# A change to a kernel

A Trainium2 kernel in raw Bass. Each change is traced through the code before it is run; then its result is given, and at the end why.

## The inputs

From the reference program:

~~~python
kernel_name = 'mk_decoder_postln_d2_seqx_r4_7dc2b3'
~~~

The reference program's inputs, by name, type and shape:

~~~text
x: float32 [8, 256, 512]
ctx_1024: float32 [8, 256, 256]
mask_BxS2_bf1: bool [8, 256]
L0_attn_wq: float32 [512, 512]
L0_attn_wk: float32 [512, 512]
L0_attn_wv: float32 [512, 512]
L0_attn_wo: float32 [512, 512]
L0_xattn_Wq: float32 [512, 512]
L0_xattn_bq: float32 [512]
L0_xattn_Wk: float32 [256, 512]
L0_xattn_bk: float32 [512]
L0_xattn_Wv: float32 [256, 512]
L0_xattn_bv: float32 [512]
L0_xattn_Wkv_dca: float32 [256, 1024]
L0_xattn_bkv_dca: float32 [1024]
L0_xattn_qn_w: float32 [32]
L0_xattn_qn_b: float32 [32]
L0_xattn_kn_w: float32 [32]
L0_xattn_kn_b: float32 [32]
L0_xattn_kn_dca_w: float32 [32]
L0_xattn_kn_dca_b: float32 [32]
L0_xattn_Wo: float32 [512, 512]
L0_xattn_bo: float32 [512]
L0_ffn_W_g: float32 [2048, 512]
L0_ffn_W_u: float32 [2048, 512]
L0_ffn_W_d: float32 [512, 2048]
L1_attn_Wq: float32 [512, 2048]
L1_attn_bq: float32 [2048]
L1_attn_Wk: float32 [512, 128]
L1_attn_bk: float32 [128]
L1_attn_Wv: float32 [512, 128]
L1_attn_bv: float32 [128]
L1_attn_Wo: float32 [2048, 512]
L1_attn_bo: float32 [512]
L1_xattn_Wq: float32 [512, 2048]
L1_xattn_Wk: float32 [256, 1024]
L1_xattn_Wv: float32 [256, 1024]
L1_xattn_Wo: float32 [2048, 512]
L1_ffn_w_fc: float32 [2048, 512]
L1_ffn_w_proj: float32 [512, 2048]
~~~

## The kernel

This version passes the check below. Parts that the changes do not touch are left out, as marked.

~~~python
from contextlib import ExitStack
import numpy as np
import concourse.bass as bass
from concourse import mybir
F32 = mybir.dt.float32
F32R = mybir.dt.float32r
BF16 = mybir.dt.bfloat16
I32 = mybir.dt.int32
U8 = mybir.dt.uint8
ALU = mybir.AluOpType
ACT = mybir.ActivationFunctionType
AX = mybir.AxisListType
RED = bass.bass_isa.ReduceOp
P = 128
B, S, D = 8, 256, 512
KD = D // P
QT = S // P
C = 256
KC = C // P
BANK = 512
# ... lines 21 to 26 left out
    def plus(self, d):
        return Batch(self.c + d, self.i, self.pairs)
# ... lines 29 to 37 left out
    def affine(self, values, waited=True):
# ... lines 39 to 44 left out
    def columns(self, scale, shift, size):
        at = (scale * (self.c % B) + shift) * size
        if self.i is None:
            return slice(at, at + size)
        return bass.ds(self.i * (2 * scale * size) + at, size)
class Plan:
    def __init__(self, prologue, first, middle, last, epilogue, events, rings, turns=1):
        self.firsts, self.lasts = (first, last) if turns > 1 else ([first], [last])
        self.prologue, self.middle, self.epilogue = prologue, middle, epilogue
# ... lines 54 to 58 left out
        self.count = {e: {} for e in events}
        self.place = {r: {} for r in rings}
        self.before = {r: {} for r in rings}
        self.buffer = {r: {} for r in rings}
        total = {e: 0 for e in events}
        for b, jobs in self.slots:
# ... lines 65 to 86 left out
    def done(self, event, batch, kind, *args):
        got = [self.count[event].get((kind, m, *args)) for m in batch.members]
        if all(g is None for g in got):
            return None
        assert None not in got, (event, kind, args, got)
        return batch.affine(got)
    def start(self, event, batch, weight, kind, *args, waited=True):
        return batch.affine([self.count[event][(kind, m, *args)] - weight for m in batch.members], waited)
    def buf(self, ring, batch, kind, *args):
        got = {self.buffer[ring][(kind, m, *args)] for m in batch.members}
        assert len(got) == 1, (ring, kind, args)
        return got.pop()
    def freed(self, ring, event, batch, kind, *args, of=None):
        keys = [self.before[ring][(kind, m, *args)] for m in batch.members]
        if keys[0] is None and batch.i is None:
            return None
        if of is not None:
            keys = [None if k is None else of(k) for k in keys]
        got = [0 if k is None else self.count[event][k] for k in keys]
        value = batch.affine(got)
        return None if isinstance(value, int) and value == 0 else value
    def walk(self, eng, do):
        for job in self.prologue:
            do(job, Batch(job[1]))
        pairs = (B - 2) // 2
        for turn, (first, last) in enumerate(zip(self.firsts, self.lasts)):
# ... lines 113 to 120 left out
        for job in self.epilogue:
            do(job, Batch(B * len(self.firsts) - 1 + job[1]))
def nonzero(value):
    return not isinstance(value, int) or value > 0
def passes(hi_lo_a, hi_lo_b):
    (ah, al), (bh, bl) = hi_lo_a, hi_lo_b
    return [(ah, bh), (ah, bl), (al, bh)]
def split_high(eng, out, in_, scale=1.0):
    return eng.activation(out, in_, ACT.Copy, scale=scale)
def split_low(eng, out, in_, high, scale=1.0):
    if scale == 1.0:
        return eng.tensor_tensor(out, in_, high.bitcast(F32), ALU.subtract)
    return eng.scalar_tensor_tensor(out, in_, scale, high.bitcast(F32), ALU.mult, ALU.subtract)
def inverse_root_column(eng, linked, n, half, root, tmp):
    eng.tensor_scalar(root.bitcast(I32), half.bitcast(I32), -0.5, RSQRT_SEED, ALU.mult, ALU.add).then_inc(linked, 1)
    for step in range(3):
        eng.wait_ge(linked, n + 2 * step + 1)
        eng.tensor_scalar(tmp, root, root, half, ALU.mult, ALU.mult).then_inc(linked, 1)
        eng.wait_ge(linked, n + 2 * step + 2)
        eng.scalar_tensor_tensor(root, tmp, 1.5, root, ALU.subtract, ALU.mult).then_inc(linked, 1)
    eng.wait_ge(linked, n + COLUMN_ROOT_STEPS)
COLUMN_ROOT_STEPS = 7
def norm_statistics(eng, linked, n, y, st, eps):
    eng.bn_stats(st[:, 0:6], y).then_inc(linked, 1)
    eng.wait_ge(linked, n + 1)
    eng.tensor_copy(st[:, 11:12], st[:, 0:1])
    eng.bn_aggr(st[:, 6:8], st[:, 0:6]).then_inc(linked, 1)
    eng.wait_ge(linked, n + 2)
    eng.tensor_scalar(st[:, 8:9], st[:, 7:8], eps, 0.5, ALU.add, ALU.mult).then_inc(linked, 1)
    eng.wait_ge(linked, n + 3)
    return eng.tensor_scalar(st[:, 9:10].bitcast(I32), st[:, 8:9].bitcast(I32), -0.5, POSITIVE_SEED, ALU.mult, ALU.add)
def newton_root(eng, rooting, n, half, root, tmp, three_halves):
    for step in range(3):
        if step:
            eng.wait_ge(rooting, n + 4 * step)
        eng.tensor_tensor(tmp, root, half, ALU.mult).then_inc(rooting, 1)
        eng.wait_ge(rooting, n + 4 * step + 1)
        eng.tensor_tensor(tmp, tmp, root, ALU.mult).then_inc(rooting, 1)
        eng.wait_ge(rooting, n + 4 * step + 2)
        eng.tensor_tensor(tmp, three_halves, tmp, ALU.subtract).then_inc(rooting, 1)
        eng.wait_ge(rooting, n + 4 * step + 3)
        ins = eng.tensor_tensor(root, root, tmp, ALU.mult)
        if step < 2:
            ins.then_inc(rooting, 1)
    return ins
STATISTICS_STEPS, POOL_ROOT_STEPS = 3, 11
def norm_root(eng, rooting, n, st, three_halves):
    return newton_root(eng, rooting, n, st[:, 8:9], st[:, 9:10], st[:, 10:11], three_halves)
def norm_apply(eng, y, out, st):
    return eng.tensor_scalar(out, y, st[:, 6:7], st[:, 9:10], ALU.subtract, ALU.mult)
def add_head(eng, out, probs, values):
    for kt, (high, low) in enumerate(probs):
        eng.matmul(out, high, values[:, kt, :, :], start=kt == 0, stop=False, skip_group_check=True)
        ins = eng.matmul(out[:, 0:32], low, values[:, kt, 0, :], start=False, stop=kt == len(probs) - 1,
                         skip_group_check=True)
    return ins
def add_columns(eng, out, sums):
    return eng.tensor_reduce(out, sums.rearrange("p h (n d) -> p h d n", n=2), AX.X, ALU.add)
def score_bank(u, r):
    return (4 * u + r) % 3 if 4 * u + r < 15 else 1
def step_lists(number, lags, batch_jobs, front):
    def step(s, prev, nxt):
        def of_heads(kind, t):
            if 0 <= t < number:
                return [(kind, 0, *divmod(t, 4))]
            return [(kind, -1, *divmod(t + number, 4))] if t < 0 and prev else []
        own = [(k[0], 0, *k[1:]) for k in batch_jobs.get(s, ())]
        if prev and s < number:
            own += [(k[0], -1, *k[1:]) for k in batch_jobs.get(s + number, ())]
        jobs = [job for kind, lag in lags[:-1] for job in of_heads(kind, s - lag)]
        jobs += [(k[0], 1, *k[1:]) for k in front.get(s, ()) if nxt]
        return jobs + [j for j in own if j[0] != "norm"] + of_heads(lags[-1][0], s - lags[-1][1]) + [j for j in own if j[0] == "norm"]
    def slot(prev, nxt):
        return [job for s in range(number) for job in step(s, prev, nxt)]
    tail = [job for s in range(number, max(batch_jobs) + 1) for job in step(s, False, False)]
    prologue = [(k[0], 0, *k[1:]) for s in sorted(front) for k in front[s]]
    return prologue, slot(False, True), slot(True, True), slot(True, False), tail
def prepare_transposed(nc, g, name, w, sources, behind):
    loaded = [g.sem(f"{name}_w{n}_loaded") for n in range(len(sources))]
    turned, high, low = g.sem(name + "_w_turned"), g.sem(name + "_w_high"), g.sem(name + "_w_low")
    tiles = [(n, it) for n in range(len(sources)) for it in range(KD)]
    with nc.sbuf_tensor(name + "_raw", [P, len(sources), KD, D], F32) as raw, nc.Block() as block:
        @block.sync
        def _(eng):
            for n, src in enumerate(sources):
                eng.dma_start(raw[:, n, :, :], src.rearrange("(o p) i -> p o i", p=P)).then_inc(loaded[n], 16)
            for place, source, semaphore in behind:
                eng.dma_start(place, source).then_inc(semaphore, 16)
        @block.tensor
        def _(eng):
            for k, (n, it) in enumerate(tiles):
                if it == 0:
                    eng.wait_ge(loaded[n], 16)
                if k >= g.NR:
                    eng.wait_ge(low, k - g.NR + 1)
                for ot in range(KD):
                    ins = eng.transpose(g.R[:, k % g.NR, ot * P:(ot + 1) * P],
                                        raw[:, n, ot, it * P:(it + 1) * P], g.ident[:, :])
                ins.then_inc(turned, 1)
        @block.scalar
        def _(eng):
            for k, (n, it) in enumerate(tiles):
                eng.wait_ge(turned, k + 1)
                split_high(eng, w[n][0][:, it, :], g.R[:, k % g.NR, :]).then_inc(high, 1)
        @block.vector
        def _(eng):
# ... lines 227 to 254 stand in the diff
        def pair(name, shape):
            return sb(name + "_hi", shape, F32R), sb(name + "_lo", shape, F32R)
        w_q, w_k, w_v, w_o = w = [pair(n, [P, KD, D]) for n in ("wq", "wk", "wv", "wo")]
        x_loaded = g.sem("x_loaded")
        halves_of_x = [(g.x[:, h * n * D:(h + 1) * n * D].rearrange("p (t d) -> p t d", d=D),
                        x[h * B // 2:(h + 1) * B // 2].rearrange("b (t p) d -> p (b t) d", p=P), x_loaded)
# ... lines 261 to 285 stand in the diff
                kind, a = job[0], job[2:]
                if kind in ring:
                    bank = g.R[:, plan.buf("R", b, kind, *a), :]
                    if (count := plan.freed("R", "low", b, kind, *a)) is not None:
                        eng.wait_ge(low, count)
                if kind == "xt":
                    eng.wait_ge(copied, plan.done("copied", b, "xload"))
                    for kt in range(KD):
                        ins = eng.transpose(bank[:, kt * P:(kt + 1) * P], xs[:, a[0], kt * P:(kt + 1) * P],
                                            g.ident[:, :])
                    ins.then_inc(full, 1)
                if kind in ("q", "k"):
                    eng.wait_ge(low, plan.done("low", b, "xt", 1))
                    wt = w_q if kind == "q" else w_k
                    for j in range(2):
                        m = 2 * a[0] + j
                        steps = [(wh[:, kt, m * P:(m + 1) * P], xh[:, kt, :])
                                 for kt in range(KD) for wh, xh in passes(wt, xT)]
                        for n, (lhs, rhs) in enumerate(steps):
                            ins = eng.matmul(bank[:, j * S:(j + 1) * S], lhs, rhs,
# ... lines 306 to 412 stand in the diff
        def _(eng):
# ... lines 414 to 469 stand in the diff
                                    g.x[:, b.columns(1, 0, QT * D)]).then_inc(copied, 1)
            plan.walk(eng, do)
def sum_products(eng, out, steps, start=True, stop=True):
    for n, (lhs, rhs) in enumerate(steps):
        ins = eng.matmul(out, lhs, rhs, start=start and n == 0, stop=stop and n == len(steps) - 1)
    return ins
def prepare_natural(nc, g, name, loads, centred, splits, prefetched=None, behind=((), ())):
    ready, high, low = [g.sem(f"{name}_w_{n}") for n in ("centred", "high", "low")]
    loaded = prefetched or g.sem(name + "_w_loaded")
    later_loads, later_splits = behind
    loaded_later = g.sem(name + "_w_loaded_later") if later_loads else None
    widest = max([v.shape[1] for v in centred], default=1)
    with nc.sbuf_tensor(name + "_means", [P, widest], F32) as means, nc.Block() as block:
        @block.sync
        def _(eng):
            for raw, source in [] if prefetched else loads:
                eng.dma_start(raw, source).then_inc(loaded, 16)
            for raw, source in later_loads:
                eng.dma_start(raw, source).then_inc(loaded_later, 16)
        @block.vector
        def _(eng):
            eng.wait_ge(loaded, 16 * len(loads))
            for c, v in enumerate(centred):
                p, blocks, width = v.shape
                m = means[0:p, 0:blocks]
                eng.tensor_reduce(m, v, AX.X, ALU.add).then_inc(ready, 1)
                eng.wait_ge(ready, 3 * c + 1)
                eng.tensor_scalar(m, m, -1.0 / width, None, ALU.mult).then_inc(ready, 1)
                eng.wait_ge(ready, 3 * c + 2)
                eng.tensor_tensor(v, v, m.unsqueeze(2).to_broadcast([p, blocks, width]), ALU.add).then_inc(ready, 1)
                eng.wait_ge(ready, 3 * c + 3)
            for n, (raw, hi, lo) in enumerate([*splits, *later_splits]):
                if n == len(splits):
                    eng.wait_ge(loaded_later, 16 * len(later_loads))
                eng.wait_ge(high, n + 1)
                split_low(eng, lo, raw, hi).then_inc(low, 1)
        @block.scalar
        def _(eng):
# ... lines 508 to 510 left out
            for raw, hi, lo in splits:
                split_high(eng, hi, raw).then_inc(high, 1)
            if later_loads:
                eng.wait_ge(loaded_later, 16 * len(later_loads))
            for raw, hi, lo in later_splits:
                split_high(eng, hi, raw).then_inc(high, 1)
def cross_attention_0(nc, g, ctx, a):
    H, HD, NDCA = 16, 32, 16
    MAIN = S - NDCA
    MT = MAIN - P
    SCALE = float(HD) ** -0.5
    EPS = 1e-6
    GR = 2
    NU = QT * GR
    NT, NP = 4, 8
    NS = 4 * NU
    lags = [("score", 0), ("max", 1), ("exp", 1), ("pt", 8), ("av", 10)]
# ... lines 528 to 533 left out
    front = {0: [("load",), ("copy", 0), ("yt",)], 2: [("k", 0)], 3: [("xt", 0), ("copy", 1)], 4: [("kn", 0)], 5: [("k", 1)],
             6: [("kt", 0)], 7: [("kn", 1), ("xt", 1)], 8: [("kt", 1)], 10: [("q", 0)], 11: [("q", 1)], 12: [("qn", 0)],
             13: [("qt", 0), ("qn", 1)], 14: [("v", 0)], 15: [("v", 1)]}
    prologue, first, middle, last, tail = step_lists(NS, lags, batch_jobs, front)
    ring = ("xt", "yt", "q", "k", "v", "qt", "kt", "pt", "at", "out")
    halves = ("xt", "yt", "v", "qt", "kt", "pt", "at")
    roots = {"q": POOL_ROOT_STEPS, "k": POOL_ROOT_STEPS, "out": POOL_ROOT_STEPS}
    plan = Plan(
        prologue, first, middle, last, tail,
        events={"full": dict.fromkeys(ring, 1), "high": dict.fromkeys(halves, 1), "low": dict.fromkeys(ring, 1),
# ... lines 544 to 549 left out
        rings={"R": (g.NR, ring), "S": (3, {"score": score_bank}), "T": (NT, {"pt": lambda u, r: 4 * u + r})})
    with ExitStack() as mem:
        def sb(name, shape, dt=F32):
            return mem.enter_context(nc.sbuf_tensor("x0_" + name, shape, dt))
        def pair(name, shape):
            return sb(name + "_hi", shape, F32R), sb(name + "_lo", shape, F32R)
        w_q, w_o = pair("wq", [P, KD, D]), pair("wo", [P, KD, D])
        w_k, w_v, w_dk, w_dv = (pair(n, [P, KC, D]) for n in ("wk", "wv", "wdk", "wdv"))
        NB = 6
        bias = sb("bias", [2 * NB, D], F32R)
# ... lines 560 to 566 left out
        with ExitStack() as raws:
            def raw(name, shape):
                return raws.enter_context(nc.sbuf_tensor("x0_raw_" + name, shape, F32))
# ... lines 570 to 591 left out
            rows = [raws.enter_context(nc.sbuf_tensor(f"x0_bias_half{i}", [1, NB, D], F32R)) for i in range(2)]
# ... lines 593 to 602 left out
            filled, scaled, stacked = g.sem("x0_constants"), g.sem("x0_norms_scaled"), g.sem("x0_bias_stacked")
            with nc.Block() as block:
                @block.sync
                def _(eng):
                    for n in range(NB):
                        for half in range(2):
                            eng.dma_start(bias[2 * n + half:2 * n + half + 1, :].bitcast(F32),
                                          rows[half][:, n, :].bitcast(F32)).then_inc(stacked, 16)
                    eng.wait_ge(stacked, 16 * 2 * NB)
                @block.gpsimd
                def _(eng):
# ... lines 614 to 616 left out
                    for name, places in regions.items():
                        for n, c0, c1 in places:
                            part = select[name][:, c0:c1]
                            eng.memset(part.bitcast(F32), 1.0).then_inc(filled, 1)
# ... lines 621 to 628 left out
                def _(eng):
                    eng.tensor_scalar(norms_q[:, :], norms[:, 0:2], SCALE, None, ALU.mult).then_inc(scaled, 1)
        xs, ys = sb("xs", [P, D]), sb("ys", [P, QT, C])
        xT = pair("xT", [P, KD, S])
        qT, kT = pair("qT", [P, KD, S]), [pair(f"kT{i}", [P, KD, S]) for i in range(2)]
        V = [sb(f"V{i}", [P, QT, H, 2, HD], F32R) for i in range(2)]
        probs = sb("probs", [P, NP, 2, S])
        probsT = [pair(f"probsT{i}", [P, BANK]) for i in range(NT)]
        nmax = sb("nmax", [P, NU, 4, 2])
        total = sb("total", [P, 2, QT, GR, 4, 2])
# ... lines 639 to 644 left out
        att = sb("att", [P, H, HD])
        attT = pair("attT", [P, KD, P])
        st = [sb(f"st{t}", [P, 12]) for t in range(QT)]
        rden = sb("rden", [P, H])
        full, high, low = g.sem("x0_bank_full"), g.sem("x0_high_split"), g.sem("x0_bank_done")
        scored, maxed, exped = g.sem("x0_scores_ready"), g.sem("x0_max_ready"), g.sem("x0_probs_ready")
        added, normed = g.sem("x0_heads_added"), g.sem("x0_heads_ready")
        copied, loaded, linked = g.sem("x0_x_copied"), g.sem("x0_ctx_loaded"), g.sem("x0_link")
        squared, affined = g.sem("x0_squares_ready"), g.sem("x0_affine_ready")
        gathered, rooting, rooted = g.sem("x0_variance_ready"), g.sem("x0_root_steps"), g.sem("x0_root_ready")
# ... lines 655 to 665 left out
            def do(job, b):
                if job[0] == "load":
                    if (count := plan.done("full", b.plus(-1), "yt")) is not None:
                        eng.wait_ge(full, count)
                    src = ctx.rearrange("b (t p) c -> p b t c", p=P)[:, b.columns(1, 0, 1)]
                    eng.dma_start(ys[:, :, :], src.rearrange("p b t c -> p (b t) c")).then_inc(loaded, 16)
# ... lines 672 to 921 left out
                    eng.tensor_tensor(x_tile, g.R[:, plan.buf("R", b, "out", qt), :], x_tile, ALU.add).then_inc(low, 1)
# ... lines 923 to 932 left out
def prepare_signs(nc, g, w_gate, w_up, w_down, gateT, upT, downT):
    NBUF = 3
    HT = 4 * KD
# ... lines 936 to 938 left out
    turned, copied = g.sem("f0_w_turned"), g.sem("f0_w_copied")
    with ExitStack() as mem:
        raw = [mem.enter_context(nc.sbuf_tensor(f"f0_raw{i}", [P, 4 * D], F32)) for i in range(NBUF)]
# ... lines 942 to 995 left out
def ternary_ffn_0(nc, g, w_gate, w_up, w_down, prefetch):
    HT = 4 * KD
    LAG = 3
    NP = 4
    def slot(prev, nxt):
        jobs = []
# ... lines 1002 to 1019 left out
    ring = ("up", "qt")
    frees = ("hid", "qt")
    ROUND_STEPS = 6
    plan = Plan(
        [("ln", 0, 0), ("ln", 0, 1), ("round", 0, 0), ("round", 0, 1), ("qt", 0, 0), ("qt", 0, 1)],
        slot(False, True), slot(True, True), slot(True, False),
        [("fin", 0, 0), ("fin", 0, 1), ("apply", 0, 0), ("apply", 0, 1)],
        events={"full": dict.fromkeys(ring, 1), "free": dict.fromkeys(frees, 1), "quant": {"round": 1},
                "turned": {"qt": 1}, "z": {"up": 1}, "silu": {"up": 1}, "high": {"hid": 1}, "low": {"hid": 1},
# ... lines 1029 to 1032 left out
        rings={"R": (4, ring), "H": (NP, {"hid": lambda m: m}), "Z": (2, {"up": lambda m: m})})
    def hid_of(key):
        return ("hid", *key[1:]) if key[0] == "up" else key
    with ExitStack() as mem:
        def sb(name, shape, dt=F32):
            return mem.enter_context(nc.sbuf_tensor("f0_" + name, shape, dt))
# ... lines 1039 to 1054 left out
        st = {n: [sb(f"st_{n}{t}", [P, 12]) for t in range(QT)] for n in ("ln", "fin")}
        full, free, quantised = g.sem("f0_bank_full"), g.sem("f0_bank_free"), g.sem("f0_x_rounded")
        turned, zed, silued = g.sem("f0_x_turned"), g.sem("f0_gate_scaled"), g.sem("f0_gate_ready")
        high, low, downed = g.sem("f0_high_split"), g.sem("f0_low_split"), g.sem("f0_down_added")
        summed, linked, filled = g.sem("f0_sum_ready"), g.sem("f0_link"), g.sem("f0_ones_filled")
        gathered, rooting, rooted = g.sem("f0_variance_ready"), g.sem("f0_root_steps"), g.sem("f0_root_ready")
# ... lines 1061 to 1181 left out
                    eng.tensor_tensor(z[zb][:, :], g.R[:, plan.buf("R", b, "up", m), 0:S], invb[b.parity][:, :],
                                      ALU.mult).then_inc(zed, 1)
# ... lines 1184 to 1189 left out
                    eng.tensor_tensor(hid[buf][:, :], act[zb][:, :], g.R[:, plan.buf("R", b, "up", m), S:2 * S],
                                      ALU.mult).then_inc(free, 1)
# ... lines 1192 to 1199 left out
                    eng.tensor_copy(st["fin"][t][:, 11:12], g.three_halves[:, :])
                    norm_statistics(eng, linked, n, x_tile, st["fin"][t], 1e-5).then_inc(gathered, 1)
# ... lines 1202 to 1205 left out
                    norm_apply(eng, x_tile, x_tile, st["fin"][t]).then_inc(linked, 1)
# ... lines 1207 to 1210 left out
def raw_weights_1(nc, g, mem, wk, bk, wv, bv, wo, bo):
    def raw(name, shape):
        return mem.enter_context(nc.sbuf_tensor("a1_raw_" + name, shape, F32))
# ... lines 1214 to 1221 left out
def self_attention_1(nc, g, w, prefetch):
    NHEADS, HD = 16, 128
    SCALE = 1.0 / HD
    def slot(prev, nxt):
        p, n = (lambda *j: [j] if prev else []), (lambda *j: [j] if nxt else [])
        return (n("load", 1) + [("score", 0), ("max", 0)] + n("xt", 1, 0) + p("av", -1) + n("xt", 1, 1) + [("exp", 0)]
                + p("out", -1, 0) + n("kq", 1) + p("out", -1, 1) + [("scale", 0)] + n("v", 1) + p("fin", -1, 0)
                + [("pt", 0)] + p("fin", -1, 1))
    ring = ("xt", "kq", "v", "pt", "av", "out")
    halves = ("xt", "kq", "v", "pt", "av")
    plan = Plan(
        [("load", 0), ("xt", 0, 0), ("xt", 0, 1), ("kq", 0), ("v", 0)], slot(False, True), slot(True, True),
        slot(True, False), [("av", 0), ("out", 0, 0), ("out", 0, 1), ("fin", 0, 0), ("fin", 0, 1)],
        events={"full": dict.fromkeys(ring, 1), "high": dict.fromkeys(halves, 1), "low": dict.fromkeys(ring, 1),
                "score": {"score": 1}, "max": {"max": 1}, "exp": {"exp": 1}, "scaled": {"scale": 1},
                "copied": {"load": 1}, "link": {"max": 1, "scale": 1, "out": STATISTICS_STEPS, "fin": 1},
                "stats": {"out": 1}, "rooting": {"out": POOL_ROOT_STEPS}, "root": {"out": 1}},
        rings={"R": (4, ring)})
    with ExitStack() as mem:
        def sb(name, shape, dt=F32):
            return mem.enter_context(nc.sbuf_tensor("a1_" + name, shape, dt))
        def pair(name, shape):
            return sb(name + "_hi", shape, F32R), sb(name + "_lo", shape, F32R)
        w_k, w_v, w_o = pair("wk", [P, KD, HD]), pair("wv", [P, KD, HD]), pair("wo", [P, D])
# ... lines 1246 to 1264 left out
        xT = pair("xT", [P, KD, S])
        kqT = [pair(f"kqT{i}", [P, 2, S]) for i in range(2)]
        V = [pair(f"V{i}", [P, QT, HD]) for i in range(2)]
        probs = [sb(f"probs{i}", [P, QT, S]) for i in range(2)]
        pT = pair("pT", [P, QT, S])
        oT = pair("oT", [P, S])
        nmax = sb("nmax", [P, QT])
        total = sb("total", [P, QT])
        st = [sb(f"st{t}", [P, 12]) for t in range(QT)]
        full, high, low = g.sem("a1_bank_full"), g.sem("a1_high_split"), g.sem("a1_bank_done")
        scored, maxed, exped = g.sem("a1_scores_ready"), g.sem("a1_max_ready"), g.sem("a1_exp_ready")
        scaled, copied, linked = g.sem("a1_probs_ready"), g.sem("a1_x_copied"), g.sem("a1_link")
        gathered, rooting, rooted = g.sem("a1_variance_ready"), g.sem("a1_root_steps"), g.sem("a1_root_ready")
# ... lines 1278 to 1284 left out
            def do(job, b):
                if job[0] == "out":
                    eng.wait_ge(gathered, plan.done("stats", b, "out", job[2]))
                    norm_root(eng, rooting, plan.start("rooting", b, POOL_ROOT_STEPS, "out", job[2], waited=False),
                              st[job[2]], g.three_halves[:, :]).then_inc(rooted, 1)
# ... lines 1290 to 1411 left out
                    eng.tensor_tensor(x_tile, g.R[:, plan.buf("R", b, "out", t), :], x_tile, ALU.add).then_inc(low, 1)
# ... lines 1413 to 1436 left out
    NPASS, NH, NKV, HD = 4, 4, 2, 128
    SCALE = float(1.0 / np.float32(np.sqrt(HD)))
    NT = 2
    def slot(prev, nxt, qkv=False, o=False):
        p, n = (lambda *j: [j] if prev else []), (lambda *j: [j] if nxt else [])
        return (
            n("load", 1) + [("score", 0, 0, 0)] + ([("qkv", 1)] if qkv else []) + p("max", -1, 1, 1) + n("yt", 1) + p("exp", -1, 1, 1) + p("av", -1, 0)
            + n("k", 1) + p("scale", -1, 1, 1) + n("xt", 1, 0) + n("xt", 1, 1)
            + [("score", 0, 1, 0), ("max", 0, 0, 0), ("exp", 0, 0, 0)] + n("q", 1, 0) + [("scale", 0, 0, 0)]
            + p("pt", -1, 2) + p("pt", -1, 3)
            + [("score", 0, 0, 1), ("max", 0, 1, 0), ("exp", 0, 1, 0)] + n("q", 1, 1) + [("scale", 0, 1, 0)]
            + p("av", -1, 1) + n("v", 1)
            + [("score", 0, 1, 1), ("max", 0, 0, 1), ("exp", 0, 0, 1)] + p("out", -1, 0) + [("pt", 0, 0)]
            + [("scale", 0, 0, 1)] + p("out", -1, 1) + [("pt", 0, 1)] + p("fin", -1, 0) + p("fin", -1, 1) + ([("o", 0)] if o else []))
    ring = ("xt", "yt", "q", "k", "v", "pt", "av", "out")
    halves = ("xt", "yt", "q", "k", "v", "pt", "av")
# ... lines 1453 to 1469 left out
        def sb(name, shape, dt=F32):
            return mem.enter_context(nc.sbuf_tensor("x1_" + name, shape, dt))
        def pair(name, shape):
            return sb(name + "_hi", shape, F32R), sb(name + "_lo", shape, F32R)
# ... lines 1474 to 1752 left out
        def sb(name, shape, dt=F32):
            return mem.enter_context(nc.sbuf_tensor("f1_" + name, shape, dt))
# ... lines 1755 to 1986 left out
            def do(job, b):
                if job == ("apply", job[1], QT - 1):
                    eng.wait_ge(linked, plan.done("link", b, "apply", QT - 1))
                    dst = out.rearrange("b (t p) d -> p b t d", p=P)[:, b.columns(1, 0, 1)]
                    eng.dma_start(dst.rearrange("p b t d -> p (b t) d"), g.x[:, b.columns(1, 0, QT * D)]
                                  .rearrange("p (t d) -> p t d", d=D)).then_inc(stored, 16)
# ... lines 1993 to 1996 left out
            def do(job, b):
                if job[0] == "fin":
                    t = job[2]
                    eng.wait_ge(gathered, plan.done("stats", b, "fin", t))
                    norm_root(eng, rooting, plan.start("rooting", b, POOL_ROOT_STEPS, "fin", t, waited=False), st[t],
                              g.three_halves[:, :]).then_inc(rooted, 1)
# ... lines 2003 to 2015 left out
    def sb(self, name, shape, dt=F32):
        return self.mem.enter_context(self.nc.sbuf_tensor(name, shape, dt))
    def sem(self, name):
        return self.mem.enter_context(self.nc.semaphore(name))
# ... lines 2020 to 2078 left out
~~~

## The check

Each version is built for the chip and then run in the instruction-level simulator with its race detector on. The run must end, and the outputs must be finite and agree with the reference within bounds. A version can fail by a data race, a semaphore race, a deadlock, NaN or inf, wrong values, a read of memory that it has not written, or a refusal by the build. The simulator fills memory that was never written with NaN and refuses most reads of bytes that still belong to an earlier tile.

## Change 1, to the kernel above

~~~diff
--- before.py
+++ after.py
@@ -227,28 +227,59 @@
             for k, (n, it) in enumerate(tiles):
                 eng.wait_ge(high, k + 1)
                 split_low(eng, w[n][1][:, it, :], g.R[:, k % g.NR, :], w[n][0][:, it, :]).then_inc(low, 1)
+def grouped_steps(steps, front):
+    def step(s, prev, nxt):
+        jobs = []
+        for job, shift in steps:
+            at, kind, *a = job
+            if at == s:
+                jobs.append((kind, shift, *a))
+        return [j for j in jobs if (j[1] == 0 or (j[1] < 0 and prev) or (j[1] > 0 and nxt))]
+    def slot(prev, nxt):
+        return [job for s in range(SLOT) for job in step(s, prev, nxt)]
+    tail = [(j[0], 0, *j[2:]) for s in range(SLOT) for j in step(s, True, False) if j[1] < 0]
+    return front, slot(False, True), slot(True, True), slot(True, False), tail
+SLOT = 8
 def self_attention_0(nc, g, x, wq, wk, wv, wo):
     H, HD = 16, 32
     SCALE = float(np.float32(1.0 / np.sqrt(HD)))
-    GR = 2
-    NU = QT * GR
-    NP, NT = 4, 4
-    NS = 4 * NU
-    lags = [("score", 0), ("max", 1), ("exp", 1), ("pt", 3), ("av", 5)]
-    tile_jobs = {12: [("norm", 0)], 14: [("at", 0)], 15: [("out", 0)], 18: [("fin", 0)],
-                 20: [("norm", 1)], 22: [("at", 1)], 23: [("out", 1)], 26: [("fin", 1)]}
-    front = {0: [("xload",)], 3: [("xt", 0)], 4: [("xt", 1)], 5: [("q", 0)], 8: [("q", 1)], 9: [("k", 0)], 10: [("k", 1)],
-             12: [("v", 0)], 13: [("v", 1)]}
-    prologue, first, middle, last, tail = step_lists(NS, lags, tile_jobs, front)
-    ring = ("xt", "q", "k", "v", "pt", "at", "out")
-    halves = ("xt", "q", "k", "v", "pt", "at")
+    G4 = 4
+    NU = 2 * KD
+    NP, NT = 4, 2
+    CAUSAL = [(0, 0), (P, 0), (P, P)]
+    def parts_of(u):
+        m, qt = divmod(u, QT)
+        return [(m, 0)] if qt == 0 else [(m, 1), (m, 2)]
+    fill = {0: [(("k", 1), 0)], 1: [(("q", 1), 0)], 3: [(("v", 1), 0), (("out", 0), -1)], 4: [(("out", 1), -1), (("fin", 0), -1)],
+            5: [(("xt", 0), 1), (("xt", 1), 1), (("k", 0), 1), (("fin", 1), -1)], 6: [(("q", 0), 1)]}
+    steps = []
+    for s in range(SLOT):
+        before = (s - 1) % NU, -1 if s < 1 else 0
+        earlier = (s - 2) % NU, -1 if s < 2 else 0
+        steps.append(((s, "rec", *divmod(before[0], QT)), before[1]))
+        steps.append(((s, "score", *divmod(s, QT)), 0))
+        steps.append(((s, "max", *divmod(s, QT)), 0))
+        steps.append(((s, "exp", *divmod(s, QT)), 0))
+        steps.append(((s, "scale", *divmod(before[0], QT)), before[1]))
+        if s == 2:
+            steps.append(((s, "xload"), 1))
+        steps += [((s, *job), shift) for job, shift in fill.get(s, ())]
+        steps += [((s, "pt", *part), earlier[1]) for part in parts_of(earlier[0])]
+        if s % 2 == 0:
+            steps.append(((s, "av", ((s - 4) % SLOT) // 2), -1 if s < 4 else 0))
+        if s == 2:
+            steps.append(((s, "v", 0), 0))
+    front = [("xload", 0), ("xt", 0, 0), ("xt", 0, 1), ("k", 0, 0), ("q", 0, 0)]
+    prologue, first, middle, last, tail = grouped_steps(steps, front)
+    ring = ("xt", "q", "k", "v", "pt", "out")
+    halves = ("xt", "q", "k", "v", "pt", "av")
     plan = Plan(
         prologue, first, middle, last, tail,
-        events={"full": dict.fromkeys(ring, 1), "high": dict.fromkeys(halves, 1), "low": dict.fromkeys(ring, 1),
-                "score": {"score": 1}, "max": {"max": 1}, "exp": {"exp": 1}, "av": {"av": 1},
-                "norm": {"norm": 1}, "copied": {"xload": 1}, "stats": {"out": 1}, "rooting": {"out": POOL_ROOT_STEPS},
-                "root": {"out": 1}, "link": {"norm": 3, "out": STATISTICS_STEPS, "fin": 1}},
-        rings={"R": (g.NR, ring), "P": (NP, {"exp": lambda u, r: 4 * u + r}), "T": (NT, {"pt": lambda u, r: 4 * u + r}), "S": (3, {"score": score_bank})})
+        events={"full": dict.fromkeys((*ring, "av"), 1), "high": dict.fromkeys(halves, 1), "low": dict.fromkeys((*ring, "av"), 1),
+                "score": {"score": 1}, "max": {"max": 1}, "exp": {"exp": 1}, "rec": {"rec": 1}, "scale": {"scale": 1},
+                "copied": {"xload": 1}, "stats": {"out": 1}, "rooting": {"out": POOL_ROOT_STEPS},
+                "root": {"out": 1}, "link": {"rec": 1, "out": STATISTICS_STEPS, "fin": 1}},
+        rings={"R": (g.NR, ring), "O": (2, {"av": lambda m: m}), "S": (2, {"score": lambda m, qt: qt})})
     with ExitStack() as mem:
         def sb(name, shape, dt=F32):
             return mem.enter_context(nc.sbuf_tensor("a0_" + name, shape, dt))
@@ -261,25 +292,26 @@
                        for n in [B * QT // 2] for h in range(2)]
         prepare_transposed(nc, g, "a0", w, [wq, wk, wv, wo], halves_of_x)
         xs = sb("xs", [P, QT, D])
-        xT = pair("xT", [P, KD, S])
-        qT = [pair(f"qT{i}", [P, KD, S]) for i in range(2)]
-        kT = [pair(f"kT{i}", [P, KD, S]) for i in range(2)]
-        V = [sb(f"V{i}", [P, QT, H, 2, HD], F32R) for i in range(2)]
-        probs = [sb(f"probs{i}", [P, 2, S]) for i in range(NP)]
-        probsT = [pair(f"probsT{i}", [P, BANK]) for i in range(NT)]
-        nmax = sb("nmax", [P, NU, 4, 2])
-        total = sb("total", [P, QT, H])
-        att = sb("att", [P, H, HD])
-        attT = pair("attT", [P, KD, P])
-        y = sb("y", [P, D])
-        st = sb("st", [P, 12])
-        rden = sb("rden", [P, H])
+        xT, qT, kT = (pair(n, [P, KD, S]) for n in ("xT", "qT", "kT"))
+        V = pair("V", [P, QT, KD, D])
+        probs = [sb(f"probs{i}", [P, G4, S]) for i in range(NP)]
+        probsT = [pair(f"probsT{i}", [P, len(CAUSAL), G4, P]) for i in range(NT)]
+        nmax = sb("nmax", [P, NU, G4])
+        total = sb("total", [P, NU, G4])
+        attT = pair("attT", [P, KD, S])
+        st = [sb(f"st{t}", [P, 12]) for t in range(QT)]
         full, high, low = g.sem("a0_bank_full"), g.sem("a0_high_split"), g.sem("a0_bank_done")
         scored, maxed, exped = g.sem("a0_scores_ready"), g.sem("a0_max_ready"), g.sem("a0_probs_ready")
-        added, normed = g.sem("a0_heads_added"), g.sem("a0_heads_ready")
+        rtotalled, scaled, zeroed = g.sem("a0_rtotals_ready"), g.sem("a0_probs_scaled"), g.sem("a0_values_zeroed")
         copied, linked = g.sem("a0_x_copied"), g.sem("a0_link")
         gathered, rooting, rooted = g.sem("a0_variance_ready"), g.sem("a0_root_steps"), g.sem("a0_root_ready")
         block = mem.enter_context(nc.Block())
+        def score_banks(b, m, qt):
+            at = plan.buf("S", b, "score", m, qt) * S
+            return g.S[:, :, at:at + (qt + 1) * P]
+        def out_half(b, m):
+            at = plan.buf("O", b, "av", m) * S
+            return g.R[:, 3, at:at + S]
         @block.tensor
         def _(eng):
             def do(job, b):
@@ -306,107 +338,93 @@
                                              start=n == 0, stop=n == len(steps) - 1)
                     ins.then_inc(full, 1)
                 if kind == "v":
-                    eng.wait_ge(low, plan.done("low", b, "xt", 1))
                     steps = [(xh[:, kt, a[0] * P:(a[0] + 1) * P], wh[:, kt, :])
                              for kt in range(KD) for xh, wh in passes(xT, w_v)]
                     for n, (lhs, rhs) in enumerate(steps):
                         ins = eng.matmul(bank, lhs, rhs, start=n == 0, stop=n == len(steps) - 1)
                     ins.then_inc(full, 1)
                 if kind == "score":
-                    u, r = a
-                    qt, gr = divmod(u, GR)
+                    m, qt = a
                     keys = (qt + 1) * P
-                    eng.wait_ge(low, plan.done("low", b, "k", 1))
-                    if (count := plan.freed("S", "exp", b, "score", u, r, of=lambda k: ("exp", *k[1:]))) is not None:
+                    eng.wait_ge(low, plan.done("low", b, "q", m // 2))
+                    if (count := plan.freed("S", "exp", b, "score", m, qt, of=lambda k: ("exp", *k[1:]))) is not None:
                         eng.wait_ge(exped, count)
-                    bank = g.S3[:, plan.buf("S", b, "score", u, r), :]
-                    qh, kh = qT[b.parity], kT[b.parity]
-                    eng.matmul(bank.rearrange("p (j k) -> p j k", j=2)[:, :, qt * P:keys],
-                               g.ident16[:, :], g.causal[:, :, :], start=True, stop=False, skip_group_check=True)
-                    rows = slice(32 * r, 32 * r + 32)
-                    for j in range(2):
-                        m = 2 * gr + j
-                        for n, (qq, kk) in enumerate(passes(qh, kh)):
-                            ins = eng.matmul(bank[:, j * S:j * S + keys], qq[rows, m, qt * P:(qt + 1) * P],
-                                             kk[rows, m, 0:keys], start=False, stop=n == 2, skip_group_check=True)
+                    banks = score_banks(b, m, qt)
+                    for r in range(G4):
+                        eng.matmul(banks[:, r, qt * P:keys], g.ident16[:, :], g.causal[:, 0, :], start=True, stop=False,
+                                   skip_group_check=True)
+                    for n, (qq, kk) in enumerate(passes(qT, kT)):
+                        for r in range(G4):
+                            rows = slice(32 * r, 32 * r + 32)
+                            ins = eng.matmul(banks[:, r, :], qq[rows, m, qt * P:(qt + 1) * P], kk[rows, m, 0:keys],
+                                             start=False, stop=n == 2, skip_group_check=True)
                     ins.then_inc(scored, 1)
                 if kind == "pt":
-                    u, r = a
-                    nk = u // GR + 1
-                    eng.wait_ge(exped, plan.done("exp", b, "exp", u, r))
-                    src = probs[plan.buf("P", b, "exp", u, r)]
-                    for j in range(2):
-                        for kt in range(nk):
-                            at = (j * nk + kt) * P
-                            ins = eng.transpose(bank[:, at:at + P], src[:, j, kt * P:(kt + 1) * P], g.ident[:, :])
+                    m, n = a
+                    qt, kt = (min(n, 1), n // 2)
+                    eng.wait_ge(scaled, plan.done("scale", b, "scale", m, qt))
+                    src = probs[(2 * m + qt) % NP]
+                    for r in range(G4):
+                        ins = eng.transpose(bank[:, r * P:(r + 1) * P], src[:, r, kt * P:(kt + 1) * P], g.ident[:, :])
                     ins.then_inc(full, 1)
                 if kind == "av":
-                    u, r = a
-                    qt, gr = divmod(u, GR)
-                    nk = qt + 1
-                    eng.wait_ge(low, plan.done("low", b, "pt", u, r))
-                    if gr == 0 and r == 0:
+                    m, = a
+                    eng.wait_ge(low, plan.done("low", b, "pt", m, 2))
+                    if m == 0:
                         eng.wait_ge(low, plan.done("low", b, "v", 1))
-                        prev = plan.done("norm", b, "norm", 0) if qt else plan.done("norm", b.plus(-1), "norm", 1)
-                        if prev is not None:
-                            eng.wait_ge(normed, prev)
-                    pT = probsT[plan.buf("T", b, "pt", u, r)]
-                    for j in range(2):
-                        h = (2 * gr + j) * 4 + r
-                        ins = add_head(eng, g.O[:, h, :], [[t[:, (j * nk + kt) * P:(j * nk + kt + 1) * P] for t in pT]
-                                                           for kt in range(nk)], V[b.parity][:, :, h, :, :])
-                    ins.then_inc(added, 1)
-                if kind == "at":
-                    eng.wait_ge(normed, plan.done("norm", b, "norm", a[0]))
-                    for kt in range(KD):
-                        ins = eng.transpose(bank[:, kt * P:(kt + 1) * P],
-                                            att[:, kt * 4:(kt + 1) * 4, :], g.ident[:, :])
+                    if (count := plan.freed("O", "low", b, "av", m)) is not None:
+                        eng.wait_ge(low, count)
+                    out = out_half(b, m)
+                    for r in range(G4):
+                        for kt in range(QT):
+                            for p, (vv, pp) in enumerate(passes(V, probsT[m % NT])):
+                                last = r == G4 - 1 and kt == 1 and p == 2
+                                if kt == 0:
+                                    ins = eng.matmul(out.rearrange("p (t q) -> p t q", t=QT), vv[:, kt, m, 96 * r:96 * r + P],
+                                                     pp[:, 0:2, r, :], start=r == 0 and p == 0, stop=False, skip_group_check=True)
+                                else:
+                                    ins = eng.matmul(out[:, P:S], vv[:, kt, m, 96 * r:96 * r + P], pp[:, 2, r, :],
+                                                     start=False, stop=last, skip_group_check=True)
                     ins.then_inc(full, 1)
                 if kind == "out":
-                    eng.wait_ge(low, plan.done("low", b, "at", a[0]))
-                    steps = [(ah[:, kt, :], wh[:, kt, :]) for kt in range(KD) for ah, wh in passes(attT, w_o)]
+                    t, = a
+                    eng.wait_ge(low, plan.done("low", b, "av", KD - 1))
+                    steps = [(ah[:, kt, t * P:(t + 1) * P], wh[:, kt, :]) for kt in range(KD) for ah, wh in passes(attT, w_o)]
                     for n, (lhs, rhs) in enumerate(steps):
                         ins = eng.matmul(bank, lhs, rhs, start=n == 0, stop=n == len(steps) - 1)
                     ins.then_inc(full, 1)
             plan.walk(eng, do)
-        def half_buffers(kind, b, a):
+        def parts(kind, b, a):
+            if kind == "av":
+                return out_half(b, a[0]), [t[:, a[0], :] for t in attT]
+            bank = g.R[:, plan.buf("R", b, kind, *a), :]
             if kind == "xt":
-                return [t[:, :, a[0] * P:(a[0] + 1) * P] for t in xT], BANK
+                return bank.rearrange("p (m n) -> p m n", m=KD), [t[:, :, a[0] * P:(a[0] + 1) * P] for t in xT]
             if kind in ("q", "k"):
-                return [t[:, 2 * a[0]:2 * a[0] + 2, :] for t in (qT if kind == "q" else kT)[b.parity]], BANK
+                return bank.rearrange("p (m n) -> p m n", m=2), [t[:, 2 * a[0]:2 * a[0] + 2, :] for t in (qT if kind == "q" else kT)]
             if kind == "v":
-                return [V[b.parity][:, a[0], :, n, :] for n in range(2)], BANK
-            if kind == "at":
-                return [t[:, :, :] for t in attT], BANK
-            width = 2 * (a[0] // GR + 1) * P
-            return [t[:, 0:width] for t in probsT[plan.buf("T", b, "pt", *a)]], width
+                return (bank.rearrange("p (h d) -> p h d", d=HD),
+                        [t[:, a[0], :, :].rearrange("p m c -> p (m c)").rearrange("p (h c) -> p h c", c=P)[:, :, 0:HD] for t in V])
+            m, n = a
+            return bank.rearrange("p (r q) -> p r q", r=G4), [t[:, n, :, :] for t in probsT[m % NT]]
         @block.scalar
         def _(eng):
             def do(job, b):
                 kind, a = job[0], job[2:]
                 if kind in halves:
-                    (hi, _), width = half_buffers(kind, b, a)
-                    bank = g.R[:, plan.buf("R", b, kind, *a), 0:width]
-                    if len(hi.shape) == 3:
-                        bank = bank.rearrange("p (m n) -> p m n", m=hi.shape[1])
+                    src, (hi, _) = parts(kind, b, a)
                     eng.wait_ge(full, plan.done("full", b, kind, *a))
-                    if kind == "pt":
-                        if (count := plan.freed("T", "av", b, kind, *a, of=lambda k: ("av", *k[1:]))) is not None:
-                            eng.wait_ge(added, count)
-                    split_high(eng, hi, bank, SCALE if kind == "q" else 1.0).then_inc(high, 1)
+                    if kind == "v" and b.i is None and b.c == 0:
+                        eng.wait_ge(zeroed, 2)
+                    split_high(eng, hi, src, SCALE if kind == "q" else 1.0).then_inc(high, 1)
                 if kind == "exp":
-                    u, r = a
-                    qt, gr = divmod(u, GR)
+                    m, qt = a
                     keys = (qt + 1) * P
-                    eng.wait_ge(maxed, plan.done("max", b, "max", u, r))
-                    if (count := plan.freed("P", "full", b, "exp", u, r, of=lambda k: ("pt", *k[1:]))) is not None:
-                        eng.wait_ge(full, count)
-                    dst = probs[plan.buf("P", b, "exp", u, r)]
-                    bank = g.S3[:, plan.buf("S", b, "score", u, r), :]
-                    for j in range(2):
-                        h = (2 * gr + j) * 4 + r
-                        ins = eng.activation(dst[:, j, 0:keys], bank[:, j * S:j * S + keys], ACT.Exp,
-                                             bias=nmax[:, u, r, j:j + 1], accum_out=total[:, qt, h:h + 1])
+                    eng.wait_ge(maxed, plan.done("max", b, "max", m, qt))
+                    banks, u = score_banks(b, m, qt), 2 * m + qt
+                    for r in range(G4):
+                        ins = eng.activation(probs[u % NP][:, r, 0:keys], banks[:, r, :], ACT.Exp,
+                                             bias=nmax[:, u, r:r + 1], accum_out=total[:, u, r:r + 1])
                     ins.then_inc(exped, 1)
             plan.walk(eng, do)
         @block.vector
@@ -414,56 +432,57 @@
             def do(job, b):
                 kind, a = job[0], job[2:]
                 if kind in halves:
-                    (hi, lo), width = half_buffers(kind, b, a)
-                    bank = g.R[:, plan.buf("R", b, kind, *a), 0:width]
-                    if len(hi.shape) == 3:
-                        bank = bank.rearrange("p (m n) -> p m n", m=hi.shape[1])
+                    src, (hi, lo) = parts(kind, b, a)
                     eng.wait_ge(high, plan.done("high", b, kind, *a))
-                    split_low(eng, lo, bank, hi, SCALE if kind == "q" else 1.0).then_inc(low, 1)
+                    split_low(eng, lo, src, hi, SCALE if kind == "q" else 1.0).then_inc(low, 1)
                 if kind == "max":
-                    u, r = a
-                    keys = (u // GR + 1) * P
-                    eng.wait_ge(scored, plan.done("score", b, "score", u, r))
-                    bank = g.S3[:, plan.buf("S", b, "score", u, r), :].rearrange("p (j k) -> p j k", j=2)
-                    eng.tensor_reduce(nmax[:, u, r, :], bank[:, :, 0:keys],
-                                      AX.X, ALU.max, negate=True).then_inc(maxed, 1)
-                if kind == "norm":
-                    qt, = a
-                    eng.wait_ge(added, plan.done("av", b, "av", qt * GR + 1, 3))
-                    n = plan.start("link", b, 3, "norm", qt)
+                    m, qt = a
+                    eng.wait_ge(scored, plan.done("score", b, "score", m, qt))
+                    eng.tensor_reduce(nmax[:, 2 * m + qt, :], score_banks(b, m, qt), AX.X, ALU.max, negate=True).then_inc(maxed, 1)
+                if kind == "rec":
+                    m, qt = a
+                    sums = total[:, 2 * m + qt, :]
+                    eng.wait_ge(exped, plan.done("exp", b, "exp", m, qt))
+                    n = plan.start("link", b, 1, "rec", m, qt)
                     if nonzero(n):
                         eng.wait_ge(linked, n)
-                    eng.tensor_scalar(rden[:, :], total[:, qt, :], 1e-8, None, ALU.add).then_inc(linked, 1)
+                    eng.tensor_scalar(sums, sums, 1e-8, None, ALU.add).then_inc(linked, 1)
                     eng.wait_ge(linked, n + 1)
-                    eng.reciprocal(rden[:, :], rden[:, :]).then_inc(linked, 1)
-                    add_columns(eng, att[:, :, :], g.O).then_inc(linked, 1)
-                    eng.wait_ge(linked, n + 3)
-                    eng.tensor_tensor(att[:, :, :], att[:, :, :],
-                                      rden[:, :].unsqueeze(2).to_broadcast([P, H, HD]), ALU.mult).then_inc(normed, 1)
+                    eng.reciprocal(sums, sums).then_inc(rtotalled, 1)
                 if kind == "out":
-                    qt, = a
-                    eng.wait_ge(full, plan.done("full", b, "out", qt))
-                    n = plan.start("link", b, STATISTICS_STEPS, "out", qt)
-                    if nonzero(n):
-                        eng.wait_ge(linked, n)
-                    x_tile = g.x[:, b.columns(QT, qt, D)]
-                    eng.tensor_tensor(y[:, :], g.R[:, plan.buf("R", b, "out", qt), :], x_tile, ALU.add).then_inc(low, 1)
-                    eng.wait_ge(low, plan.done("low", b, "out", qt))
-                    norm_statistics(eng, linked, n, y[:, :], st, 1e-5).then_inc(gathered, 1)
+                    t, = a
+                    eng.wait_ge(full, plan.done("full", b, "out", t))
+                    n = plan.start("link", b, STATISTICS_STEPS, "out", t)
+                    x_tile = g.x[:, b.columns(QT, t, D)]
+                    eng.tensor_tensor(x_tile, g.R[:, plan.buf("R", b, "out", t), :], x_tile, ALU.add).then_inc(low, 1)
+                    eng.wait_ge(low, plan.done("low", b, "out", t))
+                    eng.tensor_copy(st[t][:, 11:12], g.three_halves[:, :])
+                    norm_statistics(eng, linked, n, x_tile, st[t], 1e-5).then_inc(gathered, 1)
                 if kind == "fin":
-                    eng.wait_ge(rooted, plan.done("root", b, "out", a[0]))
-                    norm_apply(eng, y[:, :], g.x[:, b.columns(QT, a[0], D)], st).then_inc(linked, 1)
+                    t, = a
+                    x_tile = g.x[:, b.columns(QT, t, D)]
+                    eng.wait_ge(rooted, plan.done("root", b, "out", t))
+                    norm_apply(eng, x_tile, x_tile, st[t]).then_inc(linked, 1)
             plan.walk(eng, do)
         @block.gpsimd
         def _(eng):
-            def do(job, b):
-                if job[0] == "out":
-                    eng.wait_ge(gathered, plan.done("stats", b, "out", job[2]))
-                    norm_root(eng, rooting, plan.start("rooting", b, POOL_ROOT_STEPS, "out", job[2], waited=False), st,
+            for t in V:
+                eng.memset(t[:, :, :, :].bitcast(F32), 0.0).then_inc(zeroed, 1)
+            def do(job, b):
+                kind, a = job[0], job[2:]
+                if kind == "out":
+                    eng.wait_ge(gathered, plan.done("stats", b, "out", a[0]))
+                    norm_root(eng, rooting, plan.start("rooting", b, POOL_ROOT_STEPS, "out", a[0], waited=False), st[a[0]],
                               g.three_halves[:, :]).then_inc(rooted, 1)
-                if job == ("xload", 0) and b.c == 0:
-                    eng.wait_ge(x_loaded, 32)
-                if job[0] == "xload":
+                if kind == "scale":
+                    m, qt = a
+                    keys, u = (qt + 1) * P, 2 * m + qt
+                    eng.wait_ge(rtotalled, plan.done("rec", b, "rec", m, qt))
+                    eng.tensor_tensor(probs[u % NP][:, :, 0:keys], probs[u % NP][:, :, 0:keys],
+                                      total[:, u, :].unsqueeze(2).to_broadcast([P, G4, keys]), ALU.mult).then_inc(scaled, 1)
+                if kind == "xload":
+                    if b.i is None and b.c == 0:
+                        eng.wait_ge(x_loaded, 32)
                     if (count := plan.done("full", b.plus(-1), "xt", 1)) is not None:
                         eng.wait_ge(full, count)
                     eng.tensor_copy(xs[:, :, :].rearrange("p t d -> p (t d)"),
~~~

### Trace

1. The hunks in order.
   - Hunk 1 adds `grouped_steps` and `SLOT = 8`. It rewrites the job lists, events and rings: `R` with `g.NR`, `O` with 2 for `av`, and `S` with 2 keyed by `qt`.
   - Hunk 2 makes `qT`, `kT` and `V` single and changes `probs`, `probsT`, `attT` and `st`. It adds `rtotalled`, `scaled` and `zeroed`, and the helpers `score_banks` (four banks of `g.S`, one half each) and `out_half` (half of `g.R` bank 3).
   - Hunk 3 rewrites the tensor jobs `score`, `pt`, `av` and `out`, plus the splits and `exp` on scalar.
   - Hunk 4 changes vector (`max`, `rec`, `out`, `fin`) and gpsimd (V memset, `scale`, roots, `xload`).

2. Space, in bytes per partition.
   - `g.x` is 32768, the weights 65536, `xs` 4096, and `xT`/`qT`/`kT` 24576.
   - `V` is 32768, `probs` 16384, `probsT` 24576, `attT` 8192, and the small tiles 352. The sum is 209248.
   - About 208 KiB is usable, so about 3,600 remain for `ident`, `ident16`, `causal` and `three_halves`. At 128 columns those are roughly 1.3 KB. Their allocation is left out, so the total is close but shows no overflow.

3. Does the zero-padded `V` place each head correctly? Head r of group m sits at columns 128r to 128r+31. The window `96 * r:96 * r + P` starts at 0, 96, 192, 288, so the head lands at 0, 32, 64, 96 in the window. Neighbouring heads fall outside: for r=2 the window is 192..319, and heads 1 and 3 begin at 128 and 384. The output row is therefore 32r+d, which matches `w_o`. The padding is written by the memset and awaited by `eng.wait_ge(zeroed, 2)` before the first `v` split. Vector follows through `high` and tensor through `low`.

4. Are the `av` flags right? The only `start` is r=0, kt=0, p=0, over all 256 columns of the half. The rest accumulate, and kt=1 adds to columns 128..255 only. The start also clears the other half's bits, but that half's group has already stopped. The sums hold.

5. Can `av` of one half collide with reads of the other half of bank 3? `av(1)` at s=6 waits `plan.done("low", b, "pt", m, 2)`, here pt(1,2) at s=5. Vector walks av(0)'s split at s=4 before it and increments the same `low`. Scalar's read of av(0) is earlier still, because the low split waits `high`. At the wrap, av(3) at s=2 waits pt(3,2) at s=1, after av(2) at s=0. Bank 3 is handed over whole.

6. Buffers that became single.
   - `xT`: q 1 and k 1 read at s=1 and s=0, v at s=2 and s=3; the next xt is at s=5, and scalar waits its `full`.
   - `kT`, blocks 0 and 1: last read by scores at s=3, rewritten from s=5. Blocks 2 and 3 are rewritten at s=0 after s=7. `qT` follows the same pattern at s=6 and s=1.
   - `probsT[0]`: av(0) at s=4 precedes pt(2,0) at s=6 on tensor, and the split waits that `full`.
   - `probs[u % 4]`: exp(u) follows score(u), which follows pt(u-4) on tensor two steps earlier.
   - `total`: scale(u) precedes pt(u), which precedes the next batch's score(u). All are ordered.

7. The removed `wait_ge(linked, n)` in `out`: `linked` is raised only by vector, and `wait_ge(linked, n + 1)` needs every earlier increment. `wait_ge(low, ...)` stands before the statistics. No count is lost.

8. Deadlock? Tensor score(s) needs exp(s-2). Vector rec(s-1) needs exp(s-1), which needs max(s-1), earlier on vector. pt(s-2) needs scale(s-2), which gpsimd issued at step s-1. In the epilogue, s=0 runs rec(3,1), scale(3,1), pt(3,0), av(2), then pt(3,1), pt(3,2), av(3), the outs and the fins. No cycle appears.

9. Score flags: with `start=True`, the causal matmul clears bank r's bits and writes the diagonal block. For qt=1, columns 0..127 of the half are then overwritten by the first pass and the diagonal accumulates. The numbers are right. Row tile r always goes to bank r, so row tiles do not share a bank.

10. Is each score bank exclusive? `at = plan.buf("S", b, "score", m, qt) * S` gives offset 0 for qt=0 and 256 for qt=1. `g.S[:, :, at:at + (qt + 1) * P]` indexes four 512-column banks, so both buffers are halves of the same four banks. The free wait uses the previous user of the same buffer: score(1,0), unit 2, waits exp of (0,0), unit 0. Nothing there names exp of (0,1), unit 1, which reads columns 256..511 of the same banks.

11. Does another wait order score(unit 2) after exp(unit 1)? Tensor at step 1 runs score(0,1), q 1, pt(3,1), pt(3,2); step 2 opens with score(1,0).
    - score(1,0) waits low of q 0, which is old.
    - The pt jobs wait `scaled` of unit 7 of the previous batch.
    - Ring waits on `low` could help only by reaching a split issued after exp(1) on scalar. The allocation order inside `R` is left out, so another pair is tested.

12. At the end of step 7, tensor runs score(3,1), pt(2,1), pt(2,2), and then score(0,0) of the next batch. That score waits q 0 (split at step 6) and exp(3,0) (unit 6). The two pt banks need only earlier occupants freed, provided the ring has at least two banks. exp(3,1), unit 7, comes after max(3,1) and reads columns 256..511 of banks 0..3. Meanwhile score(0,0) writes columns 0..127 of those banks.
    Vector's `rec` waits exp(3,1), but tensor does not wait for that `rec` before score(0,0). These accesses are unordered, on all 128 partitions of the same banks.

13. Are disjoint columns enough? The Trainium skill's PSUM page says a TensorE write against a ScalarE or VectorE access to the same bank and quadrant collides, whether or not the bytes are disjoint, and that the guard must be by bank. The replaced code gave each score a full bank through `score_bank`. The half-bank split therefore leaves a bank conflict.

14. Weighing. Placement, flags, buffer reuse and the semaphore order hold on the printed lines. Space is tight but no overflow is shown. The fault met first is score(s) writing the `g.S` banks while exp(s-1) still reads the other half, since only exp(s-2) is awaited. The forecast is a PSUM bank conflict. The doubt is whether the detector counts disjoint halves of one bank; if it does not, the version would likely pass.

Verdict before the run: it fails with a data race (chance of passing: 40 in 100).

### Result

The version failed with a data race.

~~~text
PsumBankConflict: PSUM bank conflict (core 0): PE WRITE(banks) and the earlier DVE READ(banks) both use PSUM bank 4, partitions 0-31, and nothing orders them: the earlier instruction is DVE instruction #21 and engine PE is only synchronized with DVE instructions through #20.
Prior Instruction I-2875 : DVE TensorReduce wait:S[a0_scores_ready]>=1 out=[dt.float32@a0_nmax_set:[[32, 128], [1, 4]]] in=[dt.float32@banks_set+2048:[[4096, 128], [512, 4], [1, 128]]] op=AluOpType.max axis=AxisListType.X negate=True  update:S[a0_max_ready]++1
Current Instruction I-362 :  PE Matmult wait:S[a0_bank_done]>=4 out=[dt.float32@banks_set+2432:[[4096, 128], [1, 128]]] in=[dt.bfloat16@causal_set:[[256, 128], [1, 128]], dt.bfloat16@ident16_set:[[128, 128], [1, 128]]] start_tensor_calc=True stop_tensor_calc=False tile_size=(128, 128) tile_position=(0, 0) 
~~~

## Trying a fix

Step 10 found it: PE's causal write for score(0,1), offset 2432, and DVE's max(0,0), offset 2048, share bank 4, synchronized only through DVE #20. A repair needs whole-bank release; the four row tiles of a score here, with no wait between them, take four banks. Step 5's bank-3 order holds.

~~~diff
--- before.py
+++ after.py
@@ -280,5 +280,5 @@
                 "copied": {"xload": 1}, "stats": {"out": 1}, "rooting": {"out": POOL_ROOT_STEPS},
                 "root": {"out": 1}, "link": {"rec": 1, "out": STATISTICS_STEPS, "fin": 1}},
-        rings={"R": (g.NR, ring), "O": (2, {"av": lambda m: m}), "S": (2, {"score": lambda m, qt: qt})})
+        rings={"R": (g.NR, ring), "O": (2, {"av": lambda m: m}), "S": (1, {"score": lambda m, qt: 0})})
     with ExitStack() as mem:
         def sb(name, shape, dt=F32):
~~~

With one S buffer, `freed` names the preceding score, so PE waits for its `exp`, which itself waited for `max`; both readers are then finished, also across the batch wrap. Every wait points to an earlier job in the common order, so no deadlock should follow, and no space is added. The remaining risk is the left-out ring bookkeeping in `Plan`, or a second fault beyond the first score pair. A pass is likely. Chance of passing: 80 in 100.

The patched version passed the check.

The pass agrees with the reading that one S buffer orders every score behind the previous score's `exp`, across the batch wrap too, though the lines of `Plan` that fill the ring are left out; the patched version was not run on a chip. The patch cures the fault. It gives up the alternating halves, and with them the overlap of a score's matmuls with the previous `exp`; the rule forbids that overlap within one bank, and the wait covers all four banks at once. "Step 10 found it" holds for the banks; the pair that step 10 names is later, with `exp` as reader.

## Why change 1 failed

The rule is the PSUM page's in the Trainium skill: two engines that use one bank and quadrant need an order between them, even at disjoint columns.

Before the change, `score_bank` gave neighbouring scores different full banks. Afterwards buffer 1 is unused at its first score, so `plan.freed` returns None and nothing holds PE behind the `max`.

A chip is exposed too: such an overlap in time gives error 1004 and wrong data. Whether this first pair overlaps, with the `k` 1 matmuls between, is not run.

The trace in hindsight. Steps 10 and 13 decided it: `score_banks` halves shared banks, and the guard must be by bank. The verdict is right; the pair of step 12 is unordered too, but it is not the pair that the run reported.

Step 14 is false: "The fault met first is score(s) writing the `g.S` banks while exp(s-1) still reads the other half, since only exp(s-2) is awaited". The reported reader is a `max`, and for that first score (0,1) no `exp` is awaited. Step 11 passed over that pair and step 12 went to a later one.

The space total 209248 recounts. Step 12 assumed that the ring has at least two banks; step 2 rested on unseen constants. The result settles step 14's doubt: the detector does count disjoint columns of one bank, and the build found space. The patched version's pass bears out step 5: the halves of bank 3 were left as they were.

To carry over. When a change packs two PSUM buffers into halves of one bank, check that any two accesses by different engines to the two halves, in the same quadrant, are ordered by some chain of waits. Start with the first use of the second buffer, where a free wait kept per buffer is absent.
